# A change to a kernel

A Trainium2 kernel in raw Bass. Each change is traced through the code before it is run; then its result is given, and at the end why.

## The inputs

From the reference program:

~~~python
kernel_name = 'mk_macaron_d1_jaxref_r8_966a44'
_drawn_inputs = setup_inputs
def setup_inputs(seed: int=0):
    np.random.seed(seed)
    _w = jnp.asarray
    def _L0_attn_setup():
        import jax, jax.numpy as jnp
        import numpy as np
        HIDDEN = 256
        KEY_DIM = 256
        NUM_HEADS = 16
        EPS = 1e-05
        def rms_norm(x, w, eps=EPS):
            ms = jnp.mean(x * x, axis=-1, keepdims=True)
            return x * jax.lax.rsqrt(ms + eps) * w
        key = jax.random.key(seed)
        ks = jax.random.split(key, 6)
        bound = 1.0 / np.sqrt(HIDDEN)
        x = jax.random.normal(ks[0], (2, 256, HIDDEN), dtype=jnp.float32)
        rms_w = jnp.ones((HIDDEN,), dtype=jnp.float32)
        Wq = jax.random.uniform(ks[1], (HIDDEN, KEY_DIM), jnp.float32, -bound, bound)
        Wk = jax.random.uniform(ks[2], (HIDDEN, KEY_DIM), jnp.float32, -bound, bound)
        Wv = jax.random.uniform(ks[3], (HIDDEN, KEY_DIM), jnp.float32, -bound, bound)
        Wo = jax.random.uniform(ks[4], (KEY_DIM, HIDDEN), jnp.float32, -bound, bound)
        return {'x': x, 'rms_w': rms_w, 'Wq': Wq, 'Wk': Wk, 'Wv': Wv, 'Wo': Wo}
    _L0_attn_in = _L0_attn_setup()
    def _L0_ffn_setup():
        import jax, jax.numpy as jnp
        import numpy as np
        B, S, D, FF, E = (4, 256, 256, 1024, 2)
        key = jax.random.key(seed)
        k0, k1, k2, k3, k4 = jax.random.split(key, 5)
        s = 0.02
        return {'hidden_states': jax.random.normal(k0, (B, S, D), jnp.float32), 'gate_w': jax.random.normal(k1, (E, D), jnp.float32) * s, 'w_gate': jax.random.normal(k2, (E, FF, D), jnp.float32) * s, 'w_up': jax.random.normal(k3, (E, FF, D), jnp.float32) * s, 'w_down': jax.random.normal(k4, (E, D, FF), jnp.float32) * s}
    _L0_ffn_in = _L0_ffn_setup()
    _d = {'L0_attn_x': _L0_attn_in['x'], 'L0_attn_rms_w': _L0_attn_in['rms_w'], 'L0_attn_Wq': _L0_attn_in['Wq'], 'L0_attn_Wk': _L0_attn_in['Wk'], 'L0_attn_Wv': _L0_attn_in['Wv'], 'L0_attn_Wo': _L0_attn_in['Wo'], 'L0_ffn_gate_w': _L0_ffn_in['gate_w'], 'L0_ffn_w_gate': _L0_ffn_in['w_gate'], 'L0_ffn_w_up': _L0_ffn_in['w_up'], 'L0_ffn_w_down': _L0_ffn_in['w_down']}
    _x0 = _d['L0_attn_x']
    _d['L0_attn_x'] = jax.random.normal(jax.random.fold_in(jax.random.key(seed), 1), (8, 512, 256), dtype=_x0.dtype)
    del _x0
    return _d
def setup_inputs(seed=0):
    import zlib
    import numpy as np
    out = dict(_drawn_inputs(seed))
    spreads = {'L0_attn_rms_w': (1.0, 0.6)}
    factors = {'L0_attn_Wq': 8.0,
     'L0_attn_Wk': 8.0,
     'L0_attn_Wv': 2.836,
     'L0_attn_Wo': 2.777,
     'L0_ffn_gate_w': 5.196,
     'L0_ffn_w_gate': 3.817,
     'L0_ffn_w_up': 3.774,
     'L0_ffn_w_down': 3.773}
    for name, (base, spread) in spreads.items():
        noise = np.random.default_rng([zlib.crc32(name.encode()), seed]).standard_normal(out[name].shape)
        drawn = base * np.exp(spread * noise) if base else spread * noise
        out[name] = jnp.asarray(drawn.astype(out[name].dtype))
    for name, factor in factors.items():
        out[name] = (out[name] * factor).astype(out[name].dtype)
    return out
~~~

## The kernel

This version passes the check below. Parts that the changes do not touch are left out, as marked.

~~~python
from contextlib import ExitStack
import concourse.bass as bass
from concourse import mybir
F32 = mybir.dt.float32
F32R = mybir.dt.float32r
BF16 = mybir.dt.bfloat16
F16 = mybir.dt.float16
I32 = mybir.dt.int32
ALU = mybir.AluOpType
ACT = mybir.ActivationFunctionType
AX = mybir.AxisListType
P = 128
B, S, D = 8, 512, 256
E, FF = 2, 1024
H = 16
HD = D // H
T = S // P
KB = D // P
FB = FF // P
EPS = 1e-5
HUGE = 3e38
QPART = [0, 1, 0, 1]
KPART = [0, 0, 1, 1]
ROWS = HD * len(QPART)
MAX_ROWS = 2
MAX_AT_ROW = ROWS + 1
VW = 2 * HD + 1
HALVES = 2
HH = H // HALVES
GROUPS = 4
HG = H // GROUPS
PAIRS = HG // 2
ATTN_EXP = 5
MAX_SCALE = 2.0**15
TWO_SCALES = 2.0**113 * (1 + 0x7800 / 2**23)
WQ, WK, WV, WO = 0, D, 2 * D, 3 * D
QF = FB // 2
WE = 2 * 2 * KB * FF
DE = 2 * FB * D
XSCALE = 2.0**11
XW = D + 16
H_SCALE = 2.0**-54
PASSES = [[("first", 0)], [("first", 1)], [("first", 2), ("first", 3)], [("first", 4), ("first", 5)], [("second", 0)],
          [("second", 1)], [("first", 6)], [("first", 7), ("second", 2)], [("second", 3), ("second", 4)],
          [("second", 5)], [("second", 6)], [("second", 7)]]
ITEMS = [(n, i, what, b) for n, batches in enumerate(PASSES) for i, (what, b) in enumerate(batches)]
ITEM_OF = {(what, b): k for k, (n, i, what, b) in enumerate(ITEMS)}
SLOTS = [T * len(batches) + 1 for batches in PASSES]
ITEM_AT, SLOT_AT = [0], [0]
for batches, slots in zip(PASSES, SLOTS):
    ITEM_AT.append(ITEM_AT[-1] + len(batches))
    SLOT_AT.append(SLOT_AT[-1] + slots)
UNITS = [(n, s, q) for n, slots in enumerate(SLOTS) for s in range(slots) for q in range(2)]
MAX_SLOTS = max(SLOTS)
PLACES = MAX_SLOTS * P
MAX_COUNT = 2**10
XBUFS = 6
ROUTES = 4
ONES_UNIT = 8
SPARE = [u for u, (n, s, q) in enumerate(UNITS) if q == 1 and n in (0, 1, len(PASSES) - 1)]
LAST_EARLY = max(u for u in SPARE if UNITS[u][0] < 2)
FIRST_LATE = min(u for u in SPARE if UNITS[u][0] >= 2)
S_FILLS = [[(0, 3, 0)], [(1, 3, 0)], [(0, 0, 0), (0, 2, 128)], [(1, 0, 0), (1, 2, 128)], [(0, 1, 0), (1, 1, 256)]]
ST_FILLS = [[(0, 0, 0)], [(1, 0, 0)], [(0, 1, 0), (0, 3, 384)], [(1, 1, 0), (1, 3, 384)], [(0, 2, 0), (1, 2, 256)]]
KINDS = len(S_FILLS)
FILLS = KINDS * PAIRS
PARTS = B * GROUPS
PROJ = [("q", 0), ("k", 0), ("v", 0), ("v", 1), ("q", 1), ("k", 1)]
NP = len(PROJ)
GU_PIECES, DOWN_PIECES = 8, 4
PIECES = GU_PIECES + DOWN_PIECES + KB
UNIT_POINTS = 6
SLOT_POINTS = 2 * UNIT_POINTS
PASS_AT = [SLOT_POINTS * at for at in SLOT_AT[:4]] + [336, 396, 462, 522, 630, 738, 798, 865]
PART_AT = 115
PART_POINTS = 21
FILL_POINTS = PART_POINTS / 10
LEAD = 33
PAIR_LAG = 9
NORM_AT = [-40, -39.5, -38.5, -36, -34, -32.4]
RESIDUAL_AT = -33
PROJ_AT = [-30.7, -28.2, -25.7, -23.2, -20.7, -18.2]
STORE_LAG = 1.0
QK_IN_AT = [-22, -16, -14, -14]
MAX_PARTS_AT = 21.5
ROW_MAX_AT = 24
SOFTMAX_AT = 31
PV_LAG = 3
ROW_MIN_LAG = 0.0
HID_LAG = 0.0
TANH_LAG = 0.0
EXP_LAG = 0.0
COEF_LAG = 1.0
GATHER_LAG = 8
UPDATE_LAG = 16
OUT_AT = [122, 123.5, 125.5, 127.5]
ROUTE_STEPS = [("l_stats", 0, 0.0), ("l_stats", 1, 0.5), ("l_rstd", 0, 1.5), ("l_norm", 0, 4.0),
               ("l_split", 0, 6.0), ("l_dlogit", 0, 6.0), ("l_low", 0, 8.5), ("l_exp", 0, 10.5), ("l_prefix", 0, 11.0),
               ("l_pos", 0, 11.2), ("l_coef", 0, 13.0), ("l_scatter", 0, 14.5), ("l_load", 0, 19.0)]
START_AT = {("l_stats", 0): -60, ("l_stats", 1): -59.9, ("l_rstd", 0): -59.8, ("l_norm", 0): -59.7,
            ("l_split", 0): -59.6, ("l_dlogit", 0): -57.5, ("l_low", 0): -56.5, ("l_exp", 0): -56.4, ("l_prefix", 0): -55.9,
            ("l_pos", 0): -55.8, ("l_coef", 0): -55.7, ("l_scatter", 0): -55, ("l_load", 0): -54}
MAX_AT = [-59, -58, -57, -56, -55, -54, -53, -52, -51.2, -51, -46.8, -46.6]
SCALE_AT = [-50.5, 3.9, 23]
SPLIT_AT = [-50, -49, -48, -47, -46, 1.2, 2.2, 4, 5, 7, 13, 15, 26, 28]
def part_at(p, point):
    return PART_AT + PART_POINTS * p + point
def master():
    plan = []
    def put(at, *stage):
        plan.append((at, len(plan), stage))
    for u, (n, s, q) in enumerate(UNITS):
        p = PASS_AT[n] + SLOT_POINTS * s + UNIT_POINTS * q
        if s == 0 and q == 1:
            put(p, "flags", n)
            put(p + COEF_LAG, "coef", n)
        for kb in range(KB):
            put(p + kb, "gate", u, kb)
            put(p + 2 + kb, "up", u, kb)
            put(p + 10 + kb, "down", u, kb)
        put(p + 1 + TANH_LAG, "tanh", u)
        put(p + 3 + HID_LAG, "hid", u)
        put(p + 5.5, "h_split", u)
        if q:
            put(p + 11.3, "y_out", u // 2)
            put(p + 12.3, "y_store", u // 2)
    for k, (n, i, what, b) in enumerate(ITEMS):
        end = PASS_AT[n] + SLOT_POINTS * SLOTS[n] + 5.2 * i
        put(end + GATHER_LAG, "y_gather", k)
        at = end + UPDATE_LAG
        if what == "first":
            at = min(at, part_at(GROUPS * b, NORM_AT[0]) - 1)
        put(at, "x_update", k)
        at = PASS_AT[n] - LEAD - PAIR_LAG * (len(PASSES[n]) - 1 - i)
        if what == "second":
            at = max(at, part_at(GROUPS * b, OUT_AT[3] + 1))
        elif b >= 2:
            put(at - 8, "x_load", b)
        for stage, part, off in ROUTE_STEPS:
            if stage == "l_load":
                if i == len(PASSES[n]) - 1:
                    put(START_AT[stage, part] if n == 0 else at + off, stage, n)
            else:
                put(START_AT[stage, part] if n == 0 else at + off, stage, k, part)
    for w, at in enumerate(MAX_AT):
        put(at, "w_max", w)
    for k, at in enumerate(SCALE_AT):
        put(at, "w_scale", k)
    for w in range(PIECES):
        put(SPLIT_AT[w], "w_split", w)
    put(UNIT_POINTS * ONES_UNIT + 5.6, "ones")
    for b in range(B):
        first = GROUPS * b
        norm = [("stats", b, 0), ("stats", b, 1), ("rstd", b), ("norm", b), ("transpose", b, "attn", 0),
                ("transpose", b, "attn", 1)]
        for where, stage in zip(NORM_AT, norm):
            put(part_at(first, where), *stage)
        put(part_at(first, RESIDUAL_AT), "residual", b)
        for m in range(NP):
            put(part_at(first, PROJ_AT[m]), "proj", b, m)
            put(part_at(first, PROJ_AT[m] + STORE_LAG), "qk_store", b, m)
        out = [("transpose", b, "o", 0), ("transpose", b, "o", 1), ("out_proj", b, 0), ("out_proj", b, 1)]
        for where, stage in zip(OUT_AT, out):
            put(part_at(first, where), *stage)
    for p in range(PARTS):
        put(part_at(p, QK_IN_AT[p % GROUPS]), "qk_in", p)
        for f in range(FILLS):
            put(part_at(p, f * FILL_POINTS), "scores", p, f)
            put(part_at(p, f * FILL_POINTS) + ROW_MIN_LAG, "row_min", p, f)
            at = part_at(p, SOFTMAX_AT + (f + 0.5) * FILL_POINTS)
            put(at, "scores_t", p, f)
            put(at + EXP_LAG, "exp", p, f)
            put(at + FILL_POINTS, "p_lo", p, f)
            put(at + PV_LAG * FILL_POINTS - 0.2, "pv", p, f)
            if f % KINDS == KINDS - 1:
                put(at + PV_LAG * FILL_POINTS + 0.8, "o_norm", p, f // KINDS)
        put(part_at(p, MAX_PARTS_AT), "max_parts", p)
        put(part_at(p, ROW_MAX_AT), "row_max", p)
    return [stage for _, _, stage in sorted(plan)]
class Links:
    def __init__(self, eng, sem):
        self.eng, self.sem, self.n = eng, sem, 0
    def __call__(self, ins):
        self.n += 1
        ins.then_inc(self.sem, 1)
        self.eng.wait_ge(self.sem, self.n)
def macaron(nc, x, rms_w, gate_w, w_gate, w_up, w_down, w_attn, out):
    with ExitStack() as ctx:
        def sb(name, shape, dt):
            return ctx.enter_context(nc.sbuf_tensor(name, shape, dt))
        def bank(name):
            return ctx.enter_context(nc.psum_tensor(name, [P, S], F32))
        def sem(name):
            return ctx.enter_context(nc.semaphore(name))
        def sems(name, n):
            return [sem(f"{name}{i}") for i in range(n)]
        w16 = sb("w16", [P, E * WE], F16)
        wd16 = sb("wd16", [P, E * DE], F16)
        wa_hi = sb("wa_hi", [P, KB, 4 * D], F32R)
        wa_lo = sb("wa_lo", [P, KB, 4 * D], F32R)
        x_buf = [sb(f"x_buf{n}", [P, T, D], F32) for n in range(XBUFS)]
        o_buf = sb("o_buf", [P, T, D], F32)
        xn_f = sb("xn_f", [P, T, D], F32)
        xs_rows = sb("xs_rows", [P, T, XW], F32)
        xs = xs_rows[:, :, 0:D].bitcast(F16).rearrange("p i (a d) -> p i a d", a=2)
        xs_coef = xs_rows[:, :, D:D + 1]
        x_t = [sb(f"x_t{n}", [P, 2 * KB * PLACES], F16) for n in range(2)]
        ys = [sb(f"ys{n}", [P, D], F32) for n in range(2)]
        yt = [sb(f"yt{n}", [P, T, D], F32) for n in range(2)]
        zeros = sb("zeros", [P, XW], F32)
        xt_hi = sb("xt_hi", [P, KB, S], F32R)
        xt_lo = sb("xt_lo", [P, KB, S], F32R)
        hid = sb("hid", [P, 2, S], F32)
        h_hi = sb("h_hi", [P, 2, S], F16)
        h_lo = sb("h_lo", [P, 2, S], BF16)
        qt = sb("qt", [P, H, S], F16)
        kt = sb("kt", [P, H, S], F16)
        v_parts = [sb(f"v_parts{n}", [P, T, H, VW], F16) for n in range(2)]
        area = sb("area", [P, 11 * S], F32)
        xn = area[:, 0:T * D].rearrange("p (i d) -> p i d", i=T)
        qk_parts = area[:, 2 * S:4 * S].bitcast(F16).rearrange("p (c r n) -> p c r n", c=2, r=2)
        p_f32 = area[:, 4 * S:7 * S].rearrange("p (r n) -> p r n", r=3)
        p_f16 = area[:, 7 * S:11 * S].bitcast(F16).rearrange("p (k r n) -> p k r n", k=2, r=4)
        p_hi, p_lo = p_f16[:, 0], p_f16[:, 1]
        ident = sb("ident", [P, P], F32)
        upper = sb("upper", [P, P], BF16)
        ones = sb("ones", [P, P], BF16)
        ident16 = sb("ident16", [P, P], BF16)
        mask_s = sb("mask_s", [P, P], BF16)
        mask_t = sb("mask_t", [P, P], BF16)
        w_diff = sb("w_diff", [P, D], F32)
        rms_col = sb("rms_col", [P, KB], F32)
        minus_half = sb("minus_half", [P, T], F32)
        junk = sb("junk", [P, D], BF16)
        bn6 = sb("bn6", [P, T, 6], F32)
        mean_var = sb("mean_var", [P, T, 2], F32)
        scales = sb("scales", [P, 2, T], F32)
        shifts = sb("shifts", [P, 2, T], F32)
        minus_mean = sb("minus_mean", [P, T], F32)
        res_scale = sb("res_scale", [P, T], F32)
        tmp_pool = sb("tmp_pool", [P, 2, T], F32)
        row_min = sb("row_min", [P, 2, HG, T, T], F32)
        max_parts = sb("max_parts", [P, MAX_ROWS, HG * T], F16)
        max_rows = sb("max_rows", [MAX_ROWS * HG * T, P], F16)
        o_sum = sb("o_sum", [P, 2, T, HD], F32)
        recip = sb("recip", [P, 2, T], F32)
        l_bn6 = sb("l_bn6", [P, T, 6], F32)
        l_mean_var = sb("l_mean_var", [P, T, 2], F32)
        l_scale = sb("l_scale", [P, T], F32)
        l_shift = sb("l_shift", [P, T], F32)
        l_tmp = sb("l_tmp", [P, T], F32)
        l_minus_mean = sb("l_minus_mean", [P, T], F32)
        dlogit = sb("dlogit", [P, T], F32)
        neg_abs = sb("neg_abs", [P, T], F32)
        e_abs = sb("e_abs", [P, T], F32)
        prob = sb("prob", [P, T], F32)
        sel0 = [sb(f"sel0{n}", [P, T + 1], BF16) for n in range(2)]
        from_top = [sb(f"from_top{n}", [P, T], F32) for n in range(2)]
        from_top_i = sb("from_top_i", [P, T], I32)
        high_place = sb("high_place", [P, T], F32)
        place = [sb(f"place{n}", [P, T], I32) for n in range(ROUTES)]
        coef_in = [sb(f"coef_in{n}", [P, MAX_SLOTS], F32) for n in range(2)]
        coef = [sb(f"coef{n}", [P, MAX_SLOTS], F32) for n in range(2)]
        low_count = [sb(f"low_count{n}", [1, 1], I32) for n in range(3)]
        w_max = sb("w_max", [P, GU_PIECES + DOWN_PIECES], F32)
        w_max1 = sb("w_max1", [P, 3], F32)
        wa_max = sb("wa_max", [P, KB], F32)
        rms_abs = sb("rms_abs", [P, KB], F32)
        w_top = sb("w_top", [1, 1], F32)
        w_exp = sb("w_exp", [1, 2], I32)
        w_two = sb("w_two", [1, 2], I32)
        w_two16 = sb("w_two16", [1, 2], BF16)
        w_scale = sb("w_scale", [P, 3, 2], F32)
        g_scale = sb("g_scale", [P, 1], F32)
        y_inv = sb("y_inv", [P, 1], F32)
        s_scale = sb("s_scale", [P, 1], F32)
        ps_g, ps_u, ps_y = bank("ps_g"), bank("ps_u"), bank("ps_y")
        ps_w = [bank(f"ps_w{n}") for n in range(3)]
        ps_v = [bank(f"ps_v{n}") for n in range(2)]
        ps_o = [v[:, 0:2 * T * VW].rearrange("p (h i c) -> p h i c", h=2, i=T) for v in ps_v]
        qk_scratch = nc.dram_tensor("qk_scratch", [2 * HALVES, 2, HH, HD, S], F16, kind="Internal").ap()
        max_scratch = nc.dram_tensor("max_scratch", [GROUPS, MAX_ROWS * HG * T, P], F16, kind="Internal").ap()
        x_sorted = [nc.dram_tensor(f"x_sorted{n}", [PLACES, XW], F32, kind="Internal").ap() for n in range(2)]
        y_sorted = [nc.dram_tensor(f"y_sorted{n}", [PLACES, D], F32, kind="Internal").ap() for n in range(2)]
        w_in = sems("w_in", PIECES)
        small_in, x_in, x_out = sem("small_in"), sems("x_in", B), sems("x_out", B)
        max_saved, max_in = sem("max_saved"), sem("max_in")
        qk_saved, qk_loaded = sems("qk_saved", HALVES), sems("qk_loaded", GROUPS)
        zeroed, scattered, xt_loaded = sems("zeroed", 2), sem("scattered"), sem("xt_loaded")
        y_saved, gathered = sems("y_saved", 2), sems("gathered", 2)
        const_ready, ones_ready, diff_ready = sem("const_ready"), sem("ones_ready"), sem("diff_ready")
        zero_ready, v_ones_ready = sem("zero_ready"), sem("v_ones_ready")
        w_sum_done, w_max_done, w_top_done, w_two_done, w_scale_done = (
            sem("w_sum_done"), sem("w_max_done"), sem("w_top_done"), sem("w_two_done"), sem("w_scale_done"))
        w_two_out = sem("w_two_out")
        w_hi_done, w_ready = sem("w_hi_done"), sem("w_ready")
        l_stats, l_rstd, l_xn, l_hi, l_lo = sem("l_stats"), sem("l_rstd"), sem("l_xn"), sem("l_hi"), sem("l_lo")
        l_dlogit, l_exp, l_prefix, l_pos = sem("l_dlogit"), sem("l_exp"), sem("l_prefix"), sem("l_pos")
        stats_done, rstd_done, res_scale_done = sem("stats_done"), sem("rstd_done"), sem("res_scale_done")
        xn_ready = sem("xn_ready")
        t_done, xt_hi_done, xt_lo_done = sem("t_done"), sem("xt_hi_done"), sem("xt_lo_done")
        g_done, u_done, tanh_done = sem("g_done"), sem("u_done"), sem("tanh_done")
        gated, h_done = sem("gated"), sem("h_done")
        h_hi_done, h_lo_done = sem("h_hi_done"), sem("h_lo_done")
        down_done, y_copied, x_updated = sem("down_done"), sem("y_copied"), sem("x_updated")
        l_coef, coef_loaded, coef_done, y_inv_done = sem("l_coef"), sems("coef_loaded", 2), sem("coef_done"), sem("y_inv_done")
        proj_done, part1_done, part2_done = sem("proj_done"), sem("part1_done"), sem("part2_done")
        min_done = sem("min_done")
        s_done, max_done, max_parts_done, mt_done, max_rows_done = (
            sem("s_done"), sem("max_done"), sem("max_parts_done"), sem("mt_done"), sem("max_rows_done"))
        st_done, exp_done, pv_done = sem("st_done"), sem("exp_done"), sem("pv_done")
        s_scale_done = sem("s_scale_done")
        lo_done, lo_pool_done = sem("lo_done"), sem("lo_pool_done")
        o_summed, o_normed, wo_done, x_c_ready = sem("o_summed"), sem("o_normed"), sem("wo_done"), sem("x_c_ready")
        dve_link, pool_link = sem("dve_link"), sem("pool_link")
        def flat(ap):
            return ap.rearrange("p a b -> p (a b)")
        def w_at(kind, part, kb, f):
            return ((kind * 2 + part) * KB + kb) * FF + f
        def wd_at(part, f):
            return (part * FB + f) * D
        raw, stage, split = [], [], []
        for e in range(E):
            for kind, w in ((0, w_gate), (1, w_up)):
                for kb in range(KB):
                    n = 2 * kind + kb
                    raw.append(w[:, e, kb, :])
                    stage.append(flat((qt, kt)[e][:, 4 * n:4 * n + 4, :].bitcast(F32)))
                    split.append([w16[:, e * WE + w_at(kind, part, kb, 0):e * WE + w_at(kind, part, kb, FF)]
                                  for part in range(2)])
        for e in range(E):
            for q in range(2):
                n = 2 * e + q
                raw.append(flat(w_down[:, e, q * QF:(q + 1) * QF, :]))
                stage.append(area[:, n * QF * D:(n + 1) * QF * D])
                split.append([wd16[:, e * DE + wd_at(part, q * QF):e * DE + wd_at(part, (q + 1) * QF)]
                              for part in range(2)])
        for kb in range(KB):
            raw.append(w_attn[:, kb, :])
            stage.append(flat(x_buf[3 + kb][:]))
            split.append([w[:, kb, :] for w in (wa_hi, wa_lo)])
        order = master()
        halves = (range(T // 2), range(T // 2, T))
        def x_of(b):
            return x_buf[b % XBUFS]
        sets = {st[1:3]: n for n, st in enumerate([st for st in order if st[0] == "transpose" and st[3] == 0])}
        bank_of, free, turns = {}, {}, [None, None, None]
        for st in order:
            if st[0] in ("transpose", "proj", "out_proj", "row_max", "l_prefix", "w_scale", "scores", "scores_t"):
                n = len(free)
                bank_of[st], free[st] = ps_w[n % 3], turns[n % 3]
                turns[n % 3] = {"transpose": lambda b, kind, kb: (xt_lo_done, 2 * sets[b, kind] + kb + 1),
                                "proj": lambda b, m: (part2_done, NP * b + m + 1),
                                "out_proj": lambda b, g: (x_c_ready, 2 * b + g + 1),
                                "row_max": lambda p: (max_rows_done, p + 1),
# ... lines 356 to 359 left out
        def lo_of(f):
            if f % KINDS == KINDS - 1:
                return lo_pool_done, f // KINDS + 1
            return lo_done, f - f // KINDS + 1
        def y_stores(n, parity):
            return 16 * ((SLOT_AT[n + 1] + 1 - parity) // 2)
        def gate_bank(u):
            return ps_v[0] if u in SPARE else ps_g
        def up_bank(u):
            return ps_v[1] if u in SPARE else ps_u
        def bank_user(u):
            same = [v for v in range(max(u - 2, 0), u) if (v in SPARE) == (u in SPARE)]
            return same[-1] if same else None
        def x_t_of(n):
            return x_t[n % 2][:, 0:2 * KB * P * SLOTS[n]].rearrange("p (c t) -> p c t", c=2 * KB)
        block = ctx.enter_context(nc.Block())
        @block.sync
        def _(sp):
            def batch_view(ap, b):
                return ap[b].rearrange("(i p) d -> p i d", p=P)
# ... lines 380 to 382 left out
            def zero(n, blocks):
                for i in blocks:
                    sp.dma_start(x_sorted[n][i * P:(i + 1) * P, :], zeros[:]).then_inc(zeroed[n], 16)
            for w in range(PIECES):
                sp.dma_start(stage[w], raw[w]).then_inc(w_in[w], 16)
                if w == GU_PIECES // 2 - 1:
                    sp.wait_ge(zero_ready, 1)
# ... lines 390 to 392 left out
            for st in order:
# ... lines 394 to 415 left out
                elif what == "x_update" and ITEMS[st[1]][2] == "second":
# ... lines 417 to 419 left out
                    sp.dma_start(batch_view(out, b), x_of(b)[:]).then_inc(x_out[b], 16)
                elif what == "qk_store" and PROJ[st[2]][0] != "v":
                    b, m = st[1:]
                    kind, g = PROJ[m]
                    c = "qk".index(kind)
                    sp.wait_ge(part2_done, NP * b + m + 1)
                    sp.dma_start(qk_scratch[2 * g + c].rearrange("r h d t -> (h d) r t"),
                                 qk_parts[:, c]).then_inc(qk_saved[g], 16)
                elif what == "qk_in":
                    p = st[1]
                    b, r = p // GROUPS, p % GROUPS
                    g = r * HALVES // GROUPS
                    sp.wait_ge(qk_saved[g], 32 * (b + 1))
                    if b == 0:
                        sp.wait_ge(ones_ready, 1)
                    else:
                        sp.wait_ge(st_done, FILLS * (p - GROUPS + 1))
                    to = slice(HG * r, HG * r + HG)
                    of = slice(HG * r - HH * g, HG * r - HH * g + HG)
# ... lines 439 to 444 left out
                elif what == "row_max":
                    p = st[1]
                    g = p % GROUPS
                    heads = slice(HG * g, HG * g + HG)
                    sp.wait_ge(max_rows_done, p + 1)
# ... lines 450 to 569 left out
        def _(act):
            for st in order:
                what, ps = st[0], bank_of.get(st)
                if what == "w_max" and st[1] >= GU_PIECES:
                    w = st[1]
                    act.wait_ge(w_in[w], 16)
                    if w > GU_PIECES:
                        act.wait_ge(w_sum_done, w - GU_PIECES)
                    act.activation(flat(hid[:]), stage[w], ACT.Abs,
                                   accum_out=w_max[:, w:w + 1]).then_inc(w_sum_done, 1)
                elif what == "w_split":
                    w = st[1]
                    act.wait_ge(w_in[w], 16)
                    of = 2 if w >= GU_PIECES + DOWN_PIECES else w // GU_PIECES
                    act.wait_ge(w_scale_done, of + 1)
                    if of < 2:
                        ins = act.activation(split[w][0], stage[w], ACT.Copy, scale=w_scale[:, of, 0:1])
                    else:
                        for inv, cols in enumerate((slice(0, WO), slice(WO, WO + D))):
                            ins = act.activation(split[w][0][:, cols], stage[w][:, cols], ACT.Copy,
                                                 scale=w_scale[:, of, inv:inv + 1])
                    ins.then_inc(w_hi_done, 1)
# ... lines 592 to 635 left out
                elif what == "y_store":
# ... lines 637 to 639 left out
                    if s == 0 and n >= 2:
                        for parity in range(min(ITEM_AT[n - 1], 2)):
                            act.wait_ge(gathered[parity], 64 * ((ITEM_AT[n - 1] + 1 - parity) // 2))
                    act.dma_start(y_sorted[n % 2][s * P:(s + 1) * P, :], ys[g % 2][:]).then_inc(y_saved[g % 2], 16)
                elif what == "norm":
                    b = st[1]
                    act.wait_ge(rstd_done, b + 1)
                    if b:
                        act.wait_ge(t_done, 2 * sets[b - 1, "attn"] + 2)
                    else:
                        act.wait_ge(w_ready, GU_PIECES + DOWN_PIECES)
                    for i in range(T):
# ... lines 652 to 654 left out
                elif what == "transpose":
# ... lines 656 to 659 left out
                    act.wait_ge(t_done, 2 * n + kb + 1)
                    scale = rms_col[:, kb:kb + 1] if kind == "attn" else 1.0
                    act.activation(xt_hi[:, kb, :], ps[:], ACT.Copy, scale=scale).then_inc(xt_hi_done, 1)
                elif what == "proj":
                    b, m = st[1:]
                    kind, g = PROJ[m]
                    act.wait_ge(proj_done, NP * b + m + 1)
                    if kind == "v":
                        if b == 0:
                            act.wait_ge(v_ones_ready, 2)
                        if b >= 2:
                            act.wait_ge(pv_done, GROUPS * FILLS * (b - 1))
                        act.activation(v_parts[b % 2][:, 2 * g:2 * g + 2, :, 0:HD],
                                       ps[:].rearrange("p (i h d) -> p i h d", i=2, h=H),
                                       ACT.Copy).then_inc(part1_done, 1)
                    else:
                        if g:
                            act.wait_ge(qk_saved[0], 32 * (b + 1))
                        elif b:
                            act.wait_ge(qk_saved[1], 32 * b)
                        act.activation(qk_parts[:, "qk".index(kind), 0, :], ps[:], ACT.Copy,
                                       scale=-1.0 if kind == "q" else 1.0).then_inc(part1_done, 1)
                elif what == "row_max":
                    p = st[1]
# ... lines 684 to 700 left out
        def _(dve):
# ... lines 702 to 705 left out
            for st in order:
                what, ps = st[0], bank_of.get(st)
                if what == "w_max" and st[1] < GU_PIECES:
                    w = st[1]
                    dve.wait_ge(w_in[w], 16)
                    ins = dve.tensor_reduce(w_max[:, w:w + 1], stage[w], AX.X, ALU.max, apply_absolute_value=True)
                    if w == GU_PIECES - 1:
                        link(ins)
                        dve.tensor_reduce(w_max1[:, 0:1], w_max[:, 0:GU_PIECES], AX.X, ALU.max).then_inc(w_max_done, 1)
                elif what == "w_scale":
# ... lines 716 to 719 left out
                    elif k == 2:
                        dve.scalar_tensor_tensor(out=rms_abs[:], in0=rms_col[:], scalar=-1.0, in1=rms_col[:],
                                                 op0=ALU.mult, op1=ALU.max)
                        for kb in range(KB):
                            w = GU_PIECES + DOWN_PIECES + kb
                            dve.wait_ge(w_in[w], 16)
                            ins = dve.tensor_reduce(wa_max[:, kb:kb + 1], stage[w][:, 0:WO], AX.X, ALU.max,
                                                    apply_absolute_value=True)
                        link(ins)
# ... lines 729 to 732 left out
                    link(dve.tensor_scalar(w_exp[:, 0:1], w_top[:].bitcast(I32), 23, None, ALU.logical_shift_right))
                    link(dve.tensor_scalar(w_exp[:, 0:1], w_exp[:, 0:1], -1, 253 + (ATTN_EXP if k == 2 else 15),
                                           ALU.mult, ALU.add))
                    link(dve.tensor_scalar(w_exp[:, 0:1], w_exp[:, 0:1], 240, None, ALU.min))
                    link(dve.tensor_scalar(w_exp[:, 1:2], w_exp[:, 0:1], -1, 254, ALU.mult, ALU.add))
                    link(dve.tensor_scalar(w_two[:], w_exp[:], 23, None, ALU.logical_shift_left))
# ... lines 739 to 741 left out
                    if k == 0:
# ... lines 743 to 746 left out
                        ins.then_inc(w_scale_done, 1)
                    else:
                        ins.then_inc(w_scale_done, 1)
                        dve.wait_ge(w_scale_done, k + 1)
                        if k == 1:
                            dve.tensor_scalar(y_inv[:], y_inv[:], w_scale[:, 1, 1:2], None, ALU.mult).then_inc(y_inv_done, 1)
                        else:
                            dve.tensor_scalar(s_scale[:], w_scale[:, 2, 1:2], w_scale[:, 2, 1:2], -1.0 / 16.0,
                                              ALU.mult, ALU.mult).then_inc(s_scale_done, 1)
                    dve.wait_ge(w_scale_done, k + 1)
                elif what == "w_split":
                    w = st[1]
                    dve.wait_ge(w_hi_done, w + 1)
                    if w < GU_PIECES + DOWN_PIECES:
                        ins = dve.scalar_tensor_tensor(out=split[w][1], in0=stage[w],
                                                       scalar=w_scale[:, w // GU_PIECES, 0:1],
                                                       in1=split[w][0], op0=ALU.mult, op1=ALU.subtract)
                    else:
                        for inv, cols in enumerate((slice(0, WO), slice(WO, WO + D))):
                            ins = dve.scalar_tensor_tensor(out=split[w][1][:, cols], in0=stage[w][:, cols],
                                                           scalar=w_scale[:, 2, inv:inv + 1],
                                                           in1=split[w][0][:, cols].bitcast(F32), op0=ALU.mult,
# ... lines 769 to 786 left out
                elif what == "l_dlogit":
# ... lines 788 to 801 left out
                    dve.scalar_tensor_tensor(out=neg_abs[:], in0=dlogit[:], scalar=-1.0, in1=dlogit[:],
                                             op0=ALU.mult, op1=ALU.min).then_inc(l_dlogit, 1)
                elif what == "l_pos":
                    n = st[1]
# ... lines 806 to 833 left out
                elif what == "stats":
                    b, part = st[1:]
                    if part == 0:
                        dve.wait_ge(x_updated, ITEM_OF["first", b] + 1)
                    for i in halves[part]:
                        ins = dve.bn_stats(bn6[:, i, :], x_of(b)[:, i, :])
                    if part:
# ... lines 841 to 843 left out
                        ins.then_inc(stats_done, 1)
                elif what == "residual":
                    b = st[1]
                    dve.wait_ge(xn_ready, b + 1)
# ... lines 848 to 852 left out
                elif what == "transpose":
                    b, kind, kb = st[1:]
                    dve.wait_ge(xt_hi_done, 2 * sets[b, kind] + kb + 1)
                    if kind == "attn":
                        ins = dve.scalar_tensor_tensor(
                            out=xt_lo[:, kb, :], in0=ps[:], scalar=rms_col[:, kb:kb + 1],
                            in1=xt_hi[:, kb, :].bitcast(F32), op0=ALU.mult, op1=ALU.subtract)
                    else:
                        ins = dve.tensor_tensor(xt_lo[:, kb, :], ps[:], xt_hi[:, kb, :].bitcast(F32),
                                                ALU.subtract)
                    ins.then_inc(xt_lo_done, 1)
                elif what == "proj":
                    b, m = st[1:]
                    kind, g = PROJ[m]
                    dve.wait_ge(part1_done, NP * b + m + 1)
                    if kind == "v":
                        ins = dve.tensor_tensor(v_parts[b % 2][:, 2 * g:2 * g + 2, :, HD:2 * HD],
                                                ps[:].rearrange("p (i h d) -> p i h d", i=2, h=H),
                                                v_parts[b % 2][:, 2 * g:2 * g + 2, :, 0:HD], ALU.subtract)
                    else:
                        c = "qk".index(kind)
                        ins = dve.scalar_tensor_tensor(out=qk_parts[:, c, 1, :], in0=ps[:],
                                                       scalar=-1.0 if kind == "q" else 1.0, in1=qk_parts[:, c, 0, :],
                                                       op0=ALU.mult, op1=ALU.subtract)
                    ins.then_inc(part2_done, 1)
                elif what == "row_min":
# ... lines 879 to 883 left out
                    if kind == KINDS - 1:
                        ins = dve.tensor_reduce(minima[:, :, 0, 1], ps[:].rearrange("p (h n) -> p h n", h=2),
                                                AX.X, ALU.min)
                    elif kind < 2:
                        ins = dve.tensor_reduce(minima[:, kind, 0, 3:4], ps[:], AX.X, ALU.min)
                    else:
                        ins = dve.tensor_reduce(minima[:, kind - 2, :, 0], ps[:].rearrange("p (j n) -> p j n", j=T),
                                                AX.X, ALU.min)
                    ins.then_inc(max_done, 1)
                    if f == FILLS - 1:
                        dve.wait_ge(max_done, FILLS * p + f)
                        dve.tensor_reduce(row_min[:, p % 2, :, 0, 2], row_min[:, p % 2, :, 1:, 0], AX.X,
                                          ALU.min).then_inc(min_done, 1)
                elif what == "max_parts":
                    p = st[1]
# ... lines 899 to 912 left out
                elif what == "o_norm":
                    p, r = st[1:]
                    b = p // GROUPS
                    pair = PAIRS * p + r
                    dve.wait_ge(pv_done, KINDS * (pair + 1))
                    if p % GROUPS == 0 and r == 0 and b:
                        dve.wait_ge(t_done, 2 * sets[b - 1, "o"] + 2)
                    dve.tensor_reduce(o_sum[:], ps_o[pair % 2][:, :, :, 0:2 * HD].rearrange("p h i (r d) -> p h i d r", r=2),
# ... lines 921 to 923 left out
                    dve.wait_ge(o_summed, pair + 1)
                    at = HD * (HG * (p % GROUPS) + 2 * r)
                    dve.tensor_tensor(o_buf[:, :, at:at + 2 * HD].rearrange("p i (h d) -> p h i d", h=2), o_sum[:],
                                      recip[:].unsqueeze(3).to_broadcast([P, 2, T, HD]),
# ... lines 928 to 934 left out
        def _(pe):
            def three(out_ap, a, b, first, last, check=True):
                n = len(a)
                for i in range(n):
                    (a_hi, a_lo), (b_hi, b_lo) = a[i], b[i]
                    for j, (l, r) in enumerate(((a_hi, b_hi), (a_hi, b_lo), (a_lo, b_hi))):
                        ins = pe.matmul(out_ap, l, r, start=first and i == 0 and j == 0,
                                        stop=last and i == n - 1 and j == 2, skip_group_check=not check)
                return ins
            count, expert = {}, {}
            def gate_up(u, kind, part, kb, f):
                n, s, _ = UNITS[u]
                at = w_at(kind, part, kb, f * P)
                if s in (0, SLOTS[n] - 1):
                    at += WE * (s > 0)
                    return w16[:, at:at + P]
                return w16[:, bass.ds(expert[n, s] + at, P)]
            def down(u, part, f):
                n, s, _ = UNITS[u]
                at = wd_at(part, f)
                if s in (0, SLOTS[n] - 1):
                    at += DE * (s > 0)
                    return wd16[:, at:at + D]
                return wd16[:, bass.ds(expert[n, s] // 2 + at, D)]
            for st in order:
# ... lines 960 to 986 left out
                elif what in ("gate", "up"):
                    u, kb = st[1:]
                    n, s, q = UNITS[u]
                    kind, ps = (0, gate_bank(u)) if what == "gate" else (1, up_bank(u))
                    if what == "gate" and kb == 0 and q == 0 and 0 < s < SLOTS[n] - 1:
                        expert[n, s] = pe.snap((P * s + MAX_COUNT - count[n]) // MAX_COUNT * WE, min_val=0, max_val=WE)
                    if kb == 0:
# ... lines 994 to 997 left out
                        if s == 0 and q == 0 and what == "gate":
                            pe.wait_ge(xt_loaded, 16 * (n + 1))
                            pe.wait_ge(l_pos, ITEM_AT[n + 1])
                        if bank_user(u) is not None:
                            pe.wait_ge(gated if what == "gate" else h_done, bank_user(u) + 1)
                        elif u == FIRST_LATE:
                            pe.wait_ge(o_summed, PAIRS * PARTS)
# ... lines 1005 to 1013 left out
                    if kb == KB - 1:
                        ins.then_inc(g_done if what == "gate" else u_done, 1)
                elif what == "down":
                    u, part = st[1:]
# ... lines 1018 to 1034 left out
                elif what == "transpose":
                    b, kind, kb = st[1:]
                    if kb == 0:
                        if kind == "o":
                            pe.wait_ge(o_normed, GROUPS * PAIRS * (b + 1))
                        else:
                            pe.wait_ge(xn_ready, b + 1)
                    src = o_buf if kind == "o" else xn
                    for i in range(T):
                        ins = pe.transpose(ps[:, i * P:(i + 1) * P], src[:, i, kb * P:(kb + 1) * P], ident[:])
                    ins.then_inc(t_done, 1)
                elif what == "proj":
                    b, m = st[1:]
                    kind, g = PROJ[m]
# ... lines 1049 to 1052 left out
                    if kind == "v":
                        for t in range(2):
                            cols = slice((2 * g + t) * P, (2 * g + t + 1) * P)
                            ins = three(ps[:, t * D:(t + 1) * D],
                                        [(xt_hi[:, kb, cols], xt_lo[:, kb, cols]) for kb in range(KB)],
                                        [(wa_hi[:, kb, WV:WV + D], wa_lo[:, kb, WV:WV + D]) for kb in range(KB)],
                                        True, True)
                    else:
                        at = (WQ if kind == "q" else WK) + g * P
                        ins = three(ps[:], [(wa_hi[:, kb, at:at + P], wa_lo[:, kb, at:at + P]) for kb in range(KB)],
                                    [(xt_hi[:, kb, :], xt_lo[:, kb, :]) for kb in range(KB)], True, True)
                    ins.then_inc(proj_done, 1)
                elif what == "scores":
                    p, f = st[1:]
                    if f == 0:
                        pe.wait_ge(qk_loaded[p % GROUPS], 128 * (p // GROUPS + 1))
                    for n, (hh, i, at) in enumerate(S_FILLS[f % KINDS]):
                        h = HG * (p % GROUPS) + 2 * (f // KINDS) + hh
                        keys = P * (i + 1)
                        pe.matmul(ps[:, at:at + keys], qt[0:MAX_AT_ROW, h, i * P:keys], kt[0:MAX_AT_ROW, h, 0:keys],
# ... lines 1073 to 1081 left out
                elif what == "scores_t":
# ... lines 1083 to 1085 left out
                    for n, (hh, j, at) in enumerate(ST_FILLS[f % KINDS]):
                        h = HG * (p % GROUPS) + 2 * (f // KINDS) + hh
                        rows = slice(0, MAX_AT_ROW + MAX_ROWS)
                        pe.matmul(ps[:, at:at + S - P * j], kt[rows, h, j * P:(j + 1) * P],
# ... lines 1090 to 1093 left out
                elif what == "pv":
                    p, f = st[1:]
                    b, n = p // GROUPS, FILLS * p + f
                    pe.wait_ge(*lo_of(n))
                    if n == 0:
                        pe.wait_ge(gated, LAST_EARLY + 1)
                        pe.wait_ge(h_done, LAST_EARLY + 1)
                    elif f % KINDS == 0 and n >= 2 * KINDS:
                        pe.wait_ge(o_summed, n // KINDS - 1)
                    if f == 0 and p % GROUPS == 0:
                        pe.wait_ge(part2_done, NP * b + 4)
                    for hh, j, at in ST_FILLS[f % KINDS]:
                        h = HG * (p % GROUPS) + 2 * (f // KINDS) + hh
                        for i in range(j, T):
                            for part in (p_hi, p_lo):
# ... lines 1109 to 1126 left out
def kernel(L0_attn_x, L0_attn_rms_w, L0_attn_Wq, L0_attn_Wk, L0_attn_Wv, L0_attn_Wo, L0_ffn_gate_w,
# ... lines 1128 to 1131 left out
    def rows(w):
        w = np.asarray(w)
        w = w.reshape(*w.shape[:-2], w.shape[-2] // P, P, w.shape[-1])
        return np.ascontiguousarray(np.moveaxis(w, -2, 0))
# ... lines 1136 to 1146 left out
    args = [nc.dram_tensor(n, a.shape, mybir.dt.from_np(a.dtype), kind="ExternalInput").ap()
            for n, a in arrays.items()]
    args.append(nc.dram_tensor("out", (B, S, D), F32, kind="ExternalOutput").ap())
# ... lines 1150 to 1153 left out
~~~

## The check

Each version is built for the chip and then run in the instruction-level simulator with its race detector on. The run must end, and the outputs must be finite and agree with the reference within bounds. A version can fail by a data race, a semaphore race, a deadlock, NaN or inf, wrong values, a read of memory that it has not written, or a refusal by the build. The simulator fills memory that was never written with NaN and refuses most reads of bytes that still belong to an earlier tile. The race detector takes semaphore waits and drains, with what follows from them, as order. Queue order serves between TensorE's matmuls and transposes, except in the row-tile case below; on another engine it does not order a compute instruction's write after an earlier compute instruction's read, whatever the distance. It also counts as data races, when nothing orders them, two engines on one PSUM bank and 32-partition quadrant, reads included; two matmuls from different row tiles of one tiling mode into one bank and quadrant; and two Pool instructions in which different Q7 cores both read or both write the same 16 partitions, the cores being counted from each operand's start partition. A wait on an engine's compute instruction covers its earlier compute instructions. Most reads of SBUF or PSUM bytes last written under another tensor's name are refused, padding included.

## Change 1, to the kernel above

~~~diff
--- before.py
+++ after.py
@@ -72,8 +72,8 @@
 UNIT_POINTS = 6
 SLOT_POINTS = 2 * UNIT_POINTS
 PASS_AT = [SLOT_POINTS * at for at in SLOT_AT[:4]] + [336, 396, 462, 522, 630, 738, 798, 865]
-PART_AT = 115
-PART_POINTS = 21
+PART_AT = 97
+PART_POINTS = 21.3
 FILL_POINTS = PART_POINTS / 10
 LEAD = 33
 PAIR_LAG = 9
@@ -82,6 +82,11 @@
 PROJ_AT = [-30.7, -28.2, -25.7, -23.2, -20.7, -18.2]
 STORE_LAG = 1.0
 QK_IN_AT = [-22, -16, -14, -14]
+NORM0_AT = [-20, -19.8, -19.4, -18.4, -17, -16]
+RESIDUAL0_AT = -13
+PROJ0_AT = [-15.2, -13.7, -12.2, -10.7, -9.2, -7.7]
+QK_IN0_AT = -12
+FIRST_UPDATE_LAG = 12
 MAX_PARTS_AT = 21.5
 ROW_MAX_AT = 24
 SOFTMAX_AT = 31
@@ -129,7 +134,7 @@
         put(end + GATHER_LAG, "y_gather", k)
         at = end + UPDATE_LAG
         if what == "first":
-            at = min(at, part_at(GROUPS * b, NORM_AT[0]) - 1)
+            at = min(at, part_at(GROUPS * b, NORM_AT[0] if b else NORM0_AT[0]) - 0.5)
         put(at, "x_update", k)
         at = PASS_AT[n] - LEAD - PAIR_LAG * (len(PASSES[n]) - 1 - i)
         if what == "second":
@@ -153,17 +158,18 @@
         first = GROUPS * b
         norm = [("stats", b, 0), ("stats", b, 1), ("rstd", b), ("norm", b), ("transpose", b, "attn", 0),
                 ("transpose", b, "attn", 1)]
-        for where, stage in zip(NORM_AT, norm):
+        for where, stage in zip(NORM_AT if b else NORM0_AT, norm):
             put(part_at(first, where), *stage)
-        put(part_at(first, RESIDUAL_AT), "residual", b)
+        put(part_at(first, RESIDUAL_AT if b else RESIDUAL0_AT), "residual", b)
         for m in range(NP):
-            put(part_at(first, PROJ_AT[m]), "proj", b, m)
-            put(part_at(first, PROJ_AT[m] + STORE_LAG), "qk_store", b, m)
+            at = part_at(first, (PROJ_AT if b else PROJ0_AT)[m])
+            put(at, "proj", b, m)
+            put(at + STORE_LAG, "qk_store", b, m)
         out = [("transpose", b, "o", 0), ("transpose", b, "o", 1), ("out_proj", b, 0), ("out_proj", b, 1)]
         for where, stage in zip(OUT_AT, out):
             put(part_at(first, where), *stage)
     for p in range(PARTS):
-        put(part_at(p, QK_IN_AT[p % GROUPS]), "qk_in", p)
+        put(part_at(p, QK_IN_AT[p % GROUPS] if p else QK_IN0_AT), "qk_in", p)
         for f in range(FILLS):
             put(part_at(p, f * FILL_POINTS), "scores", p, f)
             put(part_at(p, f * FILL_POINTS) + ROW_MIN_LAG, "row_min", p, f)
~~~

### Trace

1. The hunks in order.
- Constants: `PART_AT` goes from 115 to 97 and `PART_POINTS` from 21 to 21.3. Through `part_at` this moves every attention stage of every batch. It also changes `FILL_POINTS` to 2.13.
- New names `NORM0_AT`, `RESIDUAL0_AT`, `PROJ0_AT`, `QK_IN0_AT` and `FIRST_UPDATE_LAG`.
- `x_update` cap: the list depends on `b`, and the margin is 0.5 instead of 1.
- Batch 0 uses the new lists for norm, residual, proj and `qk_store`.
- `qk_in` for p = 0 uses `QK_IN0_AT`.

No buffer, bank, semaphore, shape or wait count is edited. Only the order returned by `master()` changes, and with it the `ps_w` rotation that is computed from that order.

2. New names first. `FIRST_UPDATE_LAG` is read by no printed line; a constant costs nothing. The other four are used only as point offsets. No operand or space changes.

3. Timetable of the FFN passes, which did not move.
- `SLOTS` = 5, 5, 9, 9, ... so `SLOT_AT` = 0, 5, 10, 19, 28.
- `PASS_AT` = 0, 60, 120, 228, 336, ...

Pass 0 ends at 60, pass 1 at 120, pass 2 at 228 and pass 3 at 336.

4. Batch 0. Is its data ready before its stages come up in the order?
- Item 0: `y_gather` is at 60 + 8 = 68. `x_update` is at min(76, 97 - 20 - 0.5 = 76.5) = 76.
- Stats are at 77 and 77.2, rstd at 77.6, norm at 78.6, transposes at 80 and 81.
- Last store of pass 0: slot 4, q = 1, p = 54, so `y_store` is at 66.3.

The order 66.3, 68, 76, 77 has each producer ahead of its consumer.

5. Projections of batch 0.
- proj is at 81.8 (q0), 83.3 (k0), 84.8, 86.3, 87.8 (q1) and 89.3 (k1).
- Stores come one point later, so q0 and k0 are saved at 82.8 and 84.3.
- `qk_in` for p = 0 is at 97 - 12 = 85. It waits `qk_saved[0]` >= 32, met by those two stores of 16 each, both earlier on the same SP queue.
- q1 on ScalarE at 87.8 waits `qk_saved[0]` >= 32, also issued earlier.
- `qk_in` for p = 2 is at 97 + 42.6 - 14 = 125.6, after the g = 1 stores at 88.8 and 90.3.
- `ones` is at 53.6, before 85.

Attention weights split at 26 and 28, before 81.8. Batch 0's printed waits have their producers ahead.

6. Shared `ps_v` banks. `LAST_EARLY` is the q = 1 unit of pass 1's last slot, at 60 + 48 + 6 = 114, with `h_split` at 119.5. The first `pv` is at 97 + 31 + 1.065 + 6.39 - 0.2 = 135.26 and waits `gated` and `h_done` for `LAST_EARLY + 1`. At the end, the last `o_norm` is near 97 + 660.3 + 31 + 20.2 + 6.4 + 0.8 = 815.7, before `FIRST_LATE` at 871. Both handovers keep their producer first.

7. Batch 1. part_at(4) = 97 + 85.2 = 182.2, so its stats are at 142.2. Item 1 ends at 120: gather 128, update min(136, 141.7) = 136. In order.

8. Batch 2, the first item of the two-batch pass 2. part_at(8) = 97 + 170.4 = 267.4.
- Stats at 227.4, rstd 228.9, norm 231.4, transposes 233.4 and 235.
- `x_update`: end is 228, so 228 + 16 = 244, capped at 227.4 - 0.5 = 226.9. The cap wins.
- `y_gather` for the same item is at 228 + 8 = 236.

So the update now precedes its own gather in the order. In the old version part_at(8) was 283, the cap was 242, the gather 236 and norm 247: gather first. Is this harmless if the two stages are on different engines?

9. The last store of pass 2: slot 8, q = 1, p = 120 + 96 + 6 = 222. Then `hid` is at 225, `h_split` at 227.5, second `down` at 233, `y_out` at 233.3 and `y_store` at 234.3. The ScalarE program shows who issues it: `act.dma_start(y_sorted[n % 2][s * P:(s + 1) * P, :], ys[g % 2][:]).then_inc(y_saved[g % 2], 16)`. The ScalarE program walks `order` in one loop, so this comes after norm of batch 2 at 231.4.

10. What ScalarE's norm for b = 2 waits for: `act.wait_ge(rstd_done, b + 1)`, that is 3. rstd of batch 2 needs its statistics. The VectorE stats stage has `dve.wait_ge(x_updated, ITEM_OF["first", b] + 1)`, with `ITEM_OF["first", 2]` = 2, so `x_updated` >= 3. That is the update of item 2, which adds the gathered FFN rows.

11. Does the gather of item 2 need the final slot? `y_stores(2, 0)` = 16 * ((19 + 1) // 2) = 160, ten even stores, and the tenth is g = 18, the last slot. Pass 2 sorts batches 2 and 3 together by expert, and a token of batch 2 may lie in the last slot, so the gather must cover it. The gather's own wait lines are left out; that printed helper and the `gathered` counts show the dependence.

12. The cycle closes:
- ScalarE norm(2) at 231.4 waits rstd(2);
- rstd(2) waits VectorE stats(2) at 227.4;
- stats(2) waits `x_update`(item 2);
- the update waits `gathered` from `y_gather` at 236;
- the gather waits `y_saved` up to g = 18;
- that store is issued by ScalarE at 234.3, behind norm(2).

The wait sits in ScalarE's own instruction stream, so no timing lets the store pass it. A second cycle is likely wherever the update and gather share an engine; the engines of those stages are in omitted lines, and the first cycle does not need it.

13. Remaining items.
- First 3: gather 241.2, update 249.2, stats 312.6.
- First 4: gather 344, stats 397.8.
- First 6: gather 530, stats 568.2.
- First 7: gather 638, update 646, stats 653.4.
- Second 7: routing at max(832, 97 + 596.4 + 128.5 = 821.9) = 832, as before the pass.

Only batch 2 is inverted.

14. Weighing. Batch 0's retiming holds, and so do the bank handovers. Moving all parts 18 points earlier while pass 2 still ends at 228 puts batch 2's norm ahead of the store it depends on, on one engine. That wait cannot be met on any schedule. No race ranks above it. The forecast is a deadlock.

Verdict before the run: it deadlocks (chance of passing: 4 in 100).

### Result

The version deadlocked.

~~~text
DeadlockException: Deadlock detected!
simulate(): machine quiescent with 39 timeline(s) still parked — deadlock:
  core 0 I-1083: parked on SemWait { wait: SyncWait { sync_type: semaphore, id: 181, ant_name: Some("h_hi_done"), wait_mode: sem_ge_imm, wait_value: Some(37), wait_reg: None }, receive_overhead_ns: 35 }
  core 0 I-18865: parked on SemWait { wait: SyncWait { sync_type: semaphore, id: 207, ant_name: Some("o_normed"), wait_mode: sem_ge_imm, wait_value: Some(8), wait_reg: None }, receive_overhead_ns: 29 }
[cut]
~~~

## Trying a fix

The message names PE's "o" transpose of batch 0: `o_normed` >= `GROUPS * PAIRS` = 8, at 97 + 122 = 219. The eighth `o_norm`, part 3 pair 1, is at 160.9 + 31 + 20.235 + 6.39 + 0.8 = 219.325. VectorE meets that transpose first and waits `xt_hi_done`, which needs ScalarE, `t_done`, then this `o_norm`. `PART_POINTS = 21.3` moved the offset from 121.05 to 122.325, past `OUT_AT[0]`. `h_hi_done` >= 37 is unit 36, split at 221.5, likely held behind ScalarE's transpose. The cycle of steps 8 to 12 for batch 2 is real too and comes later. The repair must put the output transposes after `o_norm`, and batch 2's normalization after gather 236; its projections and first `qk_in` must follow. The later `OUT_AT` and, for batch 2, the compact lists do this without touching the new part timing.

~~~diff
--- before.py
+++ after.py
@@ -99,5 +99,5 @@
 GATHER_LAG = 8
 UPDATE_LAG = 16
-OUT_AT = [122, 123.5, 125.5, 127.5]
+OUT_AT = [123, 124.5, 126.5, 128.5]
 ROUTE_STEPS = [("l_stats", 0, 0.0), ("l_stats", 1, 0.5), ("l_rstd", 0, 1.5), ("l_norm", 0, 4.0),
                ("l_split", 0, 6.0), ("l_dlogit", 0, 6.0), ("l_low", 0, 8.5), ("l_exp", 0, 10.5), ("l_prefix", 0, 11.0),
@@ -135,5 +135,5 @@
         at = end + UPDATE_LAG
         if what == "first":
-            at = min(at, part_at(GROUPS * b, NORM_AT[0] if b else NORM0_AT[0]) - 0.5)
+            at = min(at, part_at(GROUPS * b, NORM0_AT[0] if b in (0, 2) else NORM_AT[0]) - 0.5)
         put(at, "x_update", k)
         at = PASS_AT[n] - LEAD - PAIR_LAG * (len(PASSES[n]) - 1 - i)
@@ -159,9 +159,9 @@
         norm = [("stats", b, 0), ("stats", b, 1), ("rstd", b), ("norm", b), ("transpose", b, "attn", 0),
                 ("transpose", b, "attn", 1)]
-        for where, stage in zip(NORM_AT if b else NORM0_AT, norm):
+        for where, stage in zip(NORM0_AT if b in (0, 2) else NORM_AT, norm):
             put(part_at(first, where), *stage)
-        put(part_at(first, RESIDUAL_AT if b else RESIDUAL0_AT), "residual", b)
+        put(part_at(first, RESIDUAL0_AT if b in (0, 2) else RESIDUAL_AT), "residual", b)
         for m in range(NP):
-            at = part_at(first, (PROJ_AT if b else PROJ0_AT)[m])
+            at = part_at(first, (PROJ0_AT if b in (0, 2) else PROJ_AT)[m])
             put(at, "proj", b, m)
             put(at + STORE_LAG, "qk_store", b, m)
@@ -170,5 +170,5 @@
             put(part_at(first, where), *stage)
     for p in range(PARTS):
-        put(part_at(p, QK_IN_AT[p % GROUPS] if p else QK_IN0_AT), "qk_in", p)
+        put(part_at(p, QK_IN0_AT if p in (0, 2 * GROUPS) else QK_IN_AT[p % GROUPS]), "qk_in", p)
         for f in range(FILLS):
             put(part_at(p, f * FILL_POINTS), "scores", p, f)
~~~

The output transposes now follow the last `o_norm`, 123 against 122.325, and end before batch b + 2 is normalized. Batch 2 runs store 234.3, gather 236, update 244, stats 247.4, norm 249, projections 252.2 to 259.7, `qk_in` 255.4 after k0's store at 254.7, scores 267.4. No wait count or buffer is edited. The second-pass routing times keep their values. The risk is a left-out wait or an ordering that the old timetable supplied; the printed producers all come first. Chance of passing: 77 in 100.

The patched version passed the check.

The run confirms that the deadlock is gone; the patched version was not run on a chip. The patch cures the fault: the transposes follow `o_norm` in `order`. It gives up one point of lead on `OUT_AT` and batch 2's early, wide spacing. The four hunks ran together, so those for batch 2 are not proven alone. "is real too" rests on left-out gather and update waits: likely. Lowering `SOFTMAX_AT` would also move the last `o_norm` forward in `order`; this was not tried.

## Why change 1 failed

The rule comes from the code: each engine's waits run in its program order, and `order` is that order. A stage's wait must not depend, directly or through other engines, on work that stands behind that wait on its own engine. Before the change 0.95 points between the last `o_norm` and `OUT_AT[0]` protected these lines. The Trainium skill's PSUM page calls the ScalarE and VectorE queues strict FIFO, so a chip would hang too (not run).

The trace in hindsight. The forecast was right, but by another cause than the one the run met. Steps 8 to 12 decided it through batch 2; the run stopped earlier, at batch 0's output transpose.

Step 5, "Batch 0's printed waits have their producers ahead", is false: the output transpose's wait has its last producer behind it. Step 14, "Batch 0's retiming holds", is false for the same reason. Its "Moving all parts 18 points earlier" is false too: part p moves 18 - 0.3p points, so part 8, the first of batch 2, moves 15.6; the overlooked 0.3 is the stretch that broke batch 0.

The batch 2 cycle is likely a real second fault, which the run did not reach; its gather and update waits rest on left-out lines. The patched version has the gather ahead of the update and the stats, so its pass does not show that this cycle would have stopped a run.

To carry over. When a schedule's spacing constant is stretched, recompute every stage whose offset was fixed by hand against the last producer it waits for, here the output transposes against the last `o_norm`, on each engine that runs both.
